# A change to a kernel

A Trainium2 kernel in raw Bass. Each change is traced through the code before it is run; then its result is given, and at the end why.

## The inputs

From the reference program:

~~~python
kernel_name = 'mk_decoder_postln_d1_seqx_r4_9b294b'
~~~

The reference program's inputs, by name, type and shape:

~~~text
x: float32 [4, 512, 256]
ctx_1024: float32 [4, 512, 256]
mask_Bx1x1xS2_ff0: float32 [4, 1, 1, 512]
L0_attn_Wq: float32 [256, 256]
L0_attn_bq: float32 [256]
L0_attn_Wk: float32 [256, 256]
L0_attn_bk: float32 [256]
L0_attn_Wv: float32 [256, 256]
L0_attn_bv: float32 [256]
L0_attn_Wg: float32 [256, 1]
L0_attn_bg: float32 [1]
L0_xattn_Wq: float32 [256, 256]
L0_xattn_bq: float32 [256]
L0_xattn_Wk: float32 [256, 256]
L0_xattn_bk: float32 [256]
L0_xattn_Wv: float32 [256, 256]
L0_xattn_bv: float32 [256]
L0_xattn_Wo: float32 [256, 256]
L0_xattn_bo: float32 [256]
L0_ffn_clip_x: float32 [1]
L0_ffn_clip_down: float32 [1]
L0_ffn_w_gate: float32 [704, 256]
L0_ffn_w_up: float32 [704, 256]
L0_ffn_w_down: float32 [256, 704]
~~~

## The kernel

This version passes the check below. Parts that the changes do not touch are left out, as marked.

~~~python
import math
from contextlib import ExitStack
import numpy as np
import concourse.bass as bass
from concourse import mybir
F32 = mybir.dt.float32
BF16 = mybir.dt.bfloat16
F16 = mybir.dt.float16
I32 = mybir.dt.int32
ALU = mybir.AluOpType
ACT = mybir.ActivationFunctionType
AX = mybir.AxisListType
P = 128
B, S, H = 4, 512, 256
NH, DH = 16, 16
I = 704
HC = H // P
CH = NH // HC
NT = S // P
GH = 4
NG = NH // GH
TG = GH * NT
VC = 32
IT = -(-I // P)
ISZ = [min(P, I - P * i) for i in range(IT)]
PARTS = 3
SPLIT_Q = (0, 1, 2, 0, 1, 0)
SPLIT_K = (0, 0, 0, 1, 1, 2)
SK = len(SPLIT_Q) * DH
SM = SK + PARTS * GH
RING = 4
MUL_KT = (0, 2)
DVE_LAG, ACT_LAG, POOL_LAG = 2, 1, 1
NP = 8
QMAX = 127.0
MAGIC = 12582912.0
LN_SHIFT = 43
EPS = 1e-5
LOW = -3.0e38
SCALE = 1.0 / math.sqrt(DH)
FT = B * S // P
TC = B * S // 512
STACK_DMAS = 2 * PARTS
class Step:
    def __init__(self, p1, shift, p2, norm, fetch, stacks):
        self.p1, self.shift, self.p2, self.norm, self.fetch, self.stacks = p1, shift, p2, norm, fetch, stacks
        self.items = [[] for _ in range(TG)]
def expand(task):
    what, rest = task[0], task[1:]
    if what in ("q", "k"):
        jobs = [(what, *rest, c) for c in range(HC)]
        return [j for job in jobs for j in (job, ("middle", *job), ("low", *job))]
    if what == "v":
        return [(what, *rest, i) for i in range(NT // 2)]
    if what == "gate":
        return [("gate", *rest, 0), ("gates", *rest), ("diagonals", *rest), ("gate", *rest, 1), ("reach", *rest)]
    if what == "pens":
        return [("pen", rest[0], t, k) for t in rest[1] for k in range(PEN_OPS)]
    if what == "lpB":
        return [("lpB", *rest, kt) for kt in range(NT)]
    if what == "residual":
        return [("x1sum", *rest, t) for t in range(NT)] + [("x1stats", *rest, t) for t in range(NT)]
    if what == "ln1":
        return [("x1", *rest, t) for t in range(NT)] + [("x1T", *rest, c) for c in range(HC)]
    if what == "wo":
        return [("c2T", *rest, c) for c in range(HC)] + [("wo", *rest, i) for i in range(NT // 2)] \
            + [("x2stats", *rest, t) for t in range(NT)]
    if what == "ln2":
        return [("x2", *rest, t) for t in range(NT)] + [("x2max", *rest)]
    if what == "wprep":
        jobs = [("wscale", *rest)]
        if rest[0] < 2:
            return jobs + [("wround", *rest, it) for it in range(IT)] + [("wturn", *rest, c) for c in range(HC)]
        return jobs + [("wround", *rest, c) for c in range(HC)] + [("wturn", *rest, i) for i in range(3)]
    return [task]
def make_plan():
    groups = [("s", 0, g) for g in range(NG)]
# ... lines 78 to 81 left out
    def add(group=None, tasks=(), at=(), fetch=(), stacks=None):
        p1 = None if group is None else groups.index(group)
        last = steps[-1] if steps else None
        if stacks is None:
            stacks = [p1 + 1] if p1 is not None and p1 + 1 < len(groups) else []
        s = Step(p1, last and last.p1, last and last.shift, last and last.p2, list(fetch), list(stacks))
        if s.shift is not None:
            at = [(0, ("shift", s.shift, 0)), (0, ("shift", s.shift, 1)), (1, ("shift", s.shift, 2)),
                  (1, ("shift", s.shift, 3)), (5, ("m", s.shift)), (6, ("load_m", s.shift))] + list(at)
        if s.norm is not None:
            at = [(2, ("last_context", s.norm)), (3, ("oT", s.norm)), (6, ("norm", s.norm))] + list(at)
        for slot, job in at:
            s.items[slot].append(job)
        for lo, hi, task in tasks:
            jobs = expand(task)
            for k, job in enumerate(jobs):
                s.items[lo + k * (hi - lo + 1) // len(jobs)].append(job)
        steps.append(s)
    add(("s", 0, 0), stacks=[2, 3], fetch=[("xT", 1), ("cT", 0), ("xres", 0), ("mask", 0), ("xres", 1), ("masks", 1)],
        tasks=[(1, 4, ("v", "s", 0)), (6, 15, ("lpB", 0))])
# ... lines 102 to 112 left out
    for b in range(2, B):
# ... lines 114 to 124 left out
        else:
            add(("c", b - 1, 0), fetch=[("xres", b), ("weights", 1)], tasks=[(2, 13, ("k", "c", b)), (2, 15, ("wprep", 0))])
            add(("c", b - 1, 1), tasks=[(2, 15, ("wprep", 1))])
            add(("c", b - 1, 2), tasks=[(7, 10, ("residual", b)), (13, 15, ("ln1", b))])
            add(("c", b - 1, 3), tasks=[(0, 4, ("q", "c", b)), (14, 14, ("x1bias", b))])
    add(("c", B - 1, 0), fetch=[("weights", 2)])
    add(("c", B - 1, 1), at=[(13, ("v", "c", B - 1, 0))])
    add(("c", B - 1, 2), at=[(4, ("v", "c", B - 1, 1))], tasks=[(8, 15, ("wo", B - 2))])
    add(("c", B - 1, 3), tasks=[(4, 12, ("ln2", B - 2))])
    add(tasks=[(2, 12, ("wprep", 2))])
    add()
    add(tasks=[(8, 15, ("wo", B - 1)), (15, 15, ("ln2", B - 1))])
    return groups, steps
PEN_OPS = 7
PROLOGUE = expand(("gate", 0)) \
# ... lines 140 to 144 left out
BANK_JOBS = ("q", "k", "v", "gate", "lpB", "x1T", "c2T", "wo", "wturn", "m", "norm")
def every_job(steps):
    return PROLOGUE + [job for s in steps for slot in s.items for job in slot]
def decoder_layer(nc, a, out):
    groups, steps = make_plan()
# ... lines 150 to 152 left out
    def last_self(b):
        return groups.index(("s", b, NG - 1))
    def last_cross(b):
        return groups.index(("c", b, NG - 1))
    with ExitStack() as whole:
        def sem(name):
            return whole.enter_context(nc.semaphore(name))
        ps = whole.enter_context(nc.psum_tensor("ps", [P, 8, 512], F32))
        MAX_BANKS, EXP_BANKS, PV_BANK, SIDE_BANKS = (0, 1), (2, 3, 4), 5, (6, 7)
        parts_d = {(x, w): nc.dram_tensor(f"parts_{x}{w}", (B, HC, PARTS, DH, CH, S), BF16, kind="Internal").ap()
                   for x in "qk" for w in "sc"}
        def sb(name, shape, dt, ctx=whole):
            return ctx.enter_context(nc.sbuf_tensor(name, shape, dt))
# ... lines 166 to 174 left out
        down_row = sb("down_row", [P, H], F32)
# ... lines 176 to 187 left out
        att = ExitStack()
        W = {n: sb("w_" + n, [P, HC, H], F32, att) for n in ("qs", "ks", "vs", "qc", "kc", "vc", "o")}
# ... lines 190 to 198 left out
        QS = sb("QS", [P, RING, GH, S], BF16, att)
        KS = sb("KS", [P, RING, GH, S], BF16, att)
# ... lines 201 to 215 left out
        penT = sb("penT", [P, len(MUL_KT), S], F32, att)
        V = {w: sb("v_" + w, [P, NT, NH, VC], F32, att) for w in "sc"}
        probs = sb("probs", [P, NP, S], F32, att)
        unused = sb("unused", [P, 2, S], BF16, att)
        mx = sb("mx", [P, 2, NT, GH], F32, att)
        mrest = sb("mrest", [P, NT, GH], F32, att)
        mparts = sb("mparts", [P, NT, PARTS, GH], BF16, att)
# ... lines 223 to 249 left out
        w_loaded = [sem(f"ffn_weight_loaded{n}") for n in range(3)]
        consts = sem("consts_made")
        biases = sem("biases_scaled")
        side_full = [sem("side_bank_full0"), sem("side_bank_full1")]
        side_free = [sem("side_bank_free0"), sem("side_bank_free1")]
        parts_made = [sem("parts_made0"), sem("parts_made1")]
        parts_stored = [sem("parts_stored0"), sem("parts_stored1")]
        pool_step = sem("pool_step")
# ... lines 258 to 264 left out
        max_done = sem("max_done")
# ... lines 266 to 269 left out
        exp_done = sem("exp_done")
# ... lines 271 to 307 left out
        y_made = sem("out_rows_made")
        out_stored = [sem("out_stored0"), sem("out_stored1")]
        def bank(u):
            return ps[:, SIDE_BANKS[u % 2], :]
        def bank_bf(u):
            return bank(u).bitcast(BF16)
        def before(eng, u):
            if u >= 2:
                eng.wait_ge(side_free[u % 2], u // 2)
        def full(eng, u):
            eng.wait_ge(side_full[u % 2], u // 2 + 1)
        def used(eng, *units):
            for bank_no in (0, 1):
                mine = [u // 2 + 1 for u in units if u % 2 == bank_no]
                if mine:
                    eng.wait_ge(side_free[bank_no], max(mine))
        def strip(t):
            return neg_abs[:, (NT - 1 - t) * P:(NT - 1 - t) * P + S]
        def norms_of(kind, b):
            return [unit[("norm", groups.index((kind, b, g)))] for g in range(NG)]
        log_kt = [kt for kt in range(NT) if kt not in MUL_KT]
        def logs(b, kt):
            return len(log_kt) * b + log_kt.index(kt) + 1
        def multiplied(n, kt):
            before_n = sum(k == "s" for k, _, _ in groups[:n])
            return GH * (len(MUL_KT) * before_n + MUL_KT.index(kt) + 1)
        slots = [(s, i) for s in steps for i in range(TG)]
        def slots_behind(lag):
            for k in range(len(slots) + lag):
                s, i = slots[k] if k < len(slots) else (None, None)
                before_s, before_i = slots[k - lag] if k >= lag else (None, None)
                yield s, i, before_s.items[before_i] if before_s else []
        def units_of(t):
            return [unit[job] for job in expand(t) if job in unit]
        def mask_row(b):
            return mask_rest[:, b - 1, :] if b else mask_row0[:, :]
        block = whole.enter_context(nc.Block())
        @block.sync
        def _(sp):
            def rows(w):
                return w.rearrange("(c p) n -> p c n", p=P)
            for what, pairs in (("gate", [(xT[:, :, :], rows(a["xT"][0])), (wg[:, :], a["Wg"]), (bg[:, :], a["bg"])]),
# ... lines 350 to 352 left out
                for dst, src in pairs:
                    sp.dma_start(dst, src).then_inc(loaded[what], 16)
            def store_parts(jobs):
                for job in jobs:
                    if job[0] == "low":
                        what, kind, b, c = job[1:]
                        w = qk_at[job[1:]]
                        sp.wait_ge(parts_made[w % 2], w // 2 + 1)
                        sp.dma_start(parts_d[(what, kind)][b, c].rearrange("a d h n -> (d h) a n"),
                                     parts[:, w % 2, :, :]).then_inc(parts_stored[w % 2], 16)
            def load_stack(n):
# ... lines 364 to 367 left out
                if n >= RING:
                    sp.wait_ge(exp_scores, TG * (n - RING + 1))
                slot, h = n % RING, GH * (g % 2)
                q_rows = parts_d[("q", kind)][b, g // 2, :, :, h:h + GH, :].rearrange("a d h n -> (a d) h n")
                for lo, hi in ((0, 3), (3, 5), (5, 6)):
                    sp.dma_start(QS[lo * DH:hi * DH, slot, :, :], q_rows[0:(hi - lo) * DH, :, :])\
                        .then_inc(stack_loaded[slot], 16)
                for part, (lo, hi) in enumerate(((0, 3), (3, 5), (5, 6))):
                    k_rows = parts_d[("k", kind)][b, g // 2, part, :, h:h + GH, :]
                    sp.dma_start(KS[lo * DH:hi * DH, slot, :, :],
                                 k_rows.unsqueeze(0).broadcast_to((hi - lo, DH, GH, S)))\
                        .then_inc(stack_loaded[slot], 16)
            first = [job for job in PROLOGUE if job[-1] == 0]
            store_parts(first)
# ... lines 382 to 389 left out
            def load_weight(n):
                src = a[("w_gate", "w_up", "w_down")[n]]
                if n == 2:
                    for c in range(HC):
                        sp.dma_start(w_raws[2][:, c * I:(c + 1) * I], src[c * P:(c + 1) * P, :])\
                            .then_inc(w_loaded[n], 16)
                else:
                    sp.dma_start(w_raw[n][:, 0:IT - 1, :], rows(src[0:P * (IT - 1), :])).then_inc(w_loaded[n], 16)
                    sp.dma_start(w_raw[n][0:ISZ[-1], IT - 1, :], src[P * (IT - 1):I, :]).then_inc(w_loaded[n], 16)
# ... lines 399 to 446 left out
        def _(pool):
            g = nc.gpsimd
            made = 0
            def const(ins):
                nonlocal made
                made += 1
                ins.then_inc(consts, 1)
                pool.wait_ge(consts, made)
# ... lines 455 to 471 left out
            def inverse_deviation():
                nonlocal norms
                norms += 1
                pool.wait_ge(var_made, norms)
                link(g.tensor_scalar(rstd[:, :], mv[:, :, 1], EPS, None, ALU.add))
                g.tensor_tensor(rstd[:, :], rstd[:, :], minus_half[:, :], ALU.pow).then_inc(rstd_made, 1)
            def link(ins):
                nonlocal chain
                chain += 1
                ins.then_inc(pool_step, 1)
                pool.wait_ge(pool_step, chain)
            def multiply(n, i):
                T = TG * n + i
                kt = i // GH
                if groups[n][2] == 0 and i % GH == 0:
                    used(pool, unit[("lpB", groups[n][1], kt)])
                pool.wait_ge(exp_done, T + 1)
                g.tensor_tensor(probs[:, T % NP, :], probs[:, T % NP, :], penT[:, MUL_KT.index(kt), :], ALU.mult)\
                    .then_inc(pen_applied, 1)
            def do(job):
                if job[0] in ("q", "k"):
                    w = qk_at[job]
                    used(pool, unit[job])
                    if w:
                        pool.wait_ge(parts_made[(w - 1) % 2], (w - 1) // 2 + 1)
                    g.tensor_tensor(rest[:, :], proj[:, w % 2, :], parts[:, w % 2, 0, :], ALU.subtract)\
                        .then_inc(rest_made, 1)
                elif job[0] == "low":
                    w = qk_at[job[1:]]
                    pool.wait_ge(middle_made, w + 1)
                    g.tensor_tensor(parts[:, w % 2, 2, :], rest[:, :], parts[:, w % 2, 1, :], ALU.subtract)\
                        .then_inc(parts_made[w % 2], 1)
                elif job[0] in ("x1stats", "x2stats") and job[2] == NT - 1:
                    inverse_deviation()
                elif job[0] == "x1bias":
                    used(pool, *[unit[("x1T", job[1], c)] for c in range(HC)])
                    pool.wait_ge(loaded["rest"], 16 * 8)
                    rows = x1[:, job[1] % 2, :, :]
                    g.tensor_tensor(rows, rows, bias_o[:, :].unsqueeze(1).broadcast_to((P, NT, H)), ALU.add)\
                        .then_inc(x1_biased, 1)
# ... lines 512 to 532 left out
        def _(act):
            s_ = nc.scalar
            def copy_out(dst, src, u):
                return s_.activation(dst, src, ACT.Copy).then_inc(side_free[u % 2], 1)
            def do(job):
                what, u = job[0], unit.get(job)
                if u is not None and what not in ("v", "wo", "norm") and job != ("wturn", 2, 2):
                    full(act, u)
                if what in ("q", "k"):
# ... lines 542 to 548 left out
                    for dst in (proj[:, w % 2, :], parts[:, w % 2, 0, :]):
                        ins = s_.activation(dst, bank(u), ACT.Identity, bias=bias_qk[:, col, c:c + 1],
                                            scale=SCALE if what == "q" else 1.0)
                    ins.then_inc(side_free[u % 2], 1)
                elif what == "middle":
                    w = qk_at[job[1:]]
                    act.wait_ge(rest_made, w + 1)
                    s_.activation(parts[:, w % 2, 1, :], rest[:, :], ACT.Copy).then_inc(middle_made, 1)
                elif what == "gate":
                    b, i = job[1:]
                    if b:
                        act.wait_ge(pen_made, b)
                    if i == 0:
                        s_.activation(z_col[:, :], bank(u)[:, 0:NT], ACT.Exp, bias=bg[:, :], scale=-1.0)\
                            .then_inc(side_free[u % 2], 1)
                    else:
                        copy_out(z_row[:, :], bank(u), u)
                elif what == "reach":
                    if job[1]:
                        act.wait_ge(pen_made, job[1])
                    act.wait_ge(gates_made, job[1] + 1)
                    s_.activation(reach[:, :], w_col[:, :], ACT.Exp, scale=math.log(S - 2.0)).then_inc(reach_exp, 1)
                elif what == "ln":
                    b = job[1]
                    act.wait_ge(pen_made, b + 1)
                    if b:
                        act.wait_ge(max_done, TG * (last_self(b - 1) + 1))
                        used(act, *units_of(("lpB", b - 1))[2:])
                    s_.activation(lp[:, :, :], pen[:, :, :], ACT.Ln, scale=2.0 ** LN_SHIFT).then_inc(lp_made, 1)
                elif what == "lpB":
                    b, kt = job[1:]
                    if b:
                        if kt in MUL_KT:
                            act.wait_ge(pen_applied, multiplied(last_self(b - 1), kt))
                        else:
                            act.wait_ge(exp_scores, TG * last_self(b - 1) + GH * (kt + 1))
                    if kt in MUL_KT:
                        s_.activation(penT[:, MUL_KT.index(kt), :], bank(u), ACT.Copy, scale=2.0 ** LN_SHIFT)\
                            .then_inc(side_free[u % 2], 1)
                    else:
                        s_.activation(lpT_hi[:, log_kt.index(kt), :], bank(u), ACT.Copy).then_inc(lp_hi_made, 1)
                elif what == "x1T":
                    copy_out(x1T[:, job[2], :], bank(u), u)
# ... lines 592 to 603 left out
                elif what == "oT":
                    n = job[1]
                    act.wait_ge(pv_done, NT * (n + 1))
                    if n:
                        full(act, unit[("norm", n - 1)])
                    s_.activation(oT[:, :], ps[:, PV_BANK, :], ACT.Copy).then_inc(o_copied, 1)
                elif what == "wturn":
                    n, i = job[1:]
# ... lines 612 to 618 left out
            def exponential(n, i):
                kind, b, g = groups[n]
                T = TG * n + i
                act.wait_ge(exp_scores, T + 1)
                if i % GH == 0 and T >= NP:
                    act.wait_ge(pv_done, (T - NP) // GH + 1)
                if kind == "c" and i == 0:
                    act.wait_ge(mask_col_made, 1)
                bias = mask_col[:, b, i // GH:i // GH + 1] if kind == "c" else 0.0
                s_.activation(probs[:, T % NP, :], ps[:, EXP_BANKS[T % 3], :], ACT.Exp, bias=bias)\
                    .then_inc(exp_done, 1)
            act.wait_ge(gate_ready, 1)
            for job in PROLOGUE:
                do(job)
            act.wait_ge(loaded["rest"], 16 * 8)
            for s, i, items in slots_behind(ACT_LAG):
                if s is not None and s.p2 is not None:
                    exponential(s.p2, i)
                for job in items:
                    do(job)
            s_.activation(sig[:, :], clips[:, :], ACT.Exp, scale=-1.0).then_inc(f_exp, 1)
            act.wait_ge(f_exp, 1)
            s_.activation(table_call[:, :], clips[:, :], ACT.Silu).then_inc(table_ready, 1)
            for c in range(TC):
                act.wait_ge(xq_turned, c + 1)
# ... lines 644 to 654 left out
            def integers(tc):
                cols = slice(tc * 512, (tc + 1) * 512)
                for i, (lo, hi) in enumerate(H_GROUPS):
                    m = ISZ[lo]
                    act.wait_ge(h_rounded, len(H_GROUPS) * (tc - 1) + i + 1)
                    s_.activation(h_int[0:m, lo:hi, cols], h_all[0:m, lo:hi, cols], ACT.Copy, bias=-MAGIC)\
                        .then_inc(h_ints, 1)
# ... lines 662 to 672 left out
        def _(dve):
# ... lines 674 to 676 left out
            def link(ins):
                nonlocal chain
                chain += 1
                ins.then_inc(dve_step, 1)
                dve.wait_ge(dve_step, chain)
            def shift_parts(n):
                m = mx[:, n % 2, :, :]
                return [lambda: v.tensor_scalar(mparts[:, :, 0, :], m, -1.0, None, ALU.mult),
                        lambda: v.scalar_tensor_tensor(mrest[:, :, :], m, -1.0, mparts[:, :, 0, :],
                                                       ALU.mult, ALU.subtract),
                        lambda: v.tensor_copy(mparts[:, :, 1, :], mrest[:, :, :]),
                        lambda: v.tensor_tensor(mparts[:, :, 2, :], mrest[:, :, :], mparts[:, :, 1, :],
                                                ALU.subtract)]
            def row_max(n, i):
                kind, b, g = groups[n]
                j, t = i // NT, i % NT
                if kind == "s" and g == 0 and i == 0:
                    dve.wait_ge(lp_made, b + 1)
                dve.wait_ge(max_scores, TG * n + i + 1)
                v.tensor_tensor_reduce(out=unused[:, i % 2, :], in0=ps[:, MAX_BANKS[i % 2], :],
                                       in1=lp[:, t, :] if kind == "s" else mask_row(b),
                                       scale=1.0, scalar=LOW, op0=ALU.add, op1=ALU.max,
                                       accum_out=mx[:, n % 2, t, j:j + 1]).then_inc(max_done, 1)
            def normalise(n):
                kind, b, g = groups[n]
                u = unit[("norm", n)]
                full(dve, u)
                if n:
                    used(dve, unit[("norm", n - 1)])
                o = bank(u).rearrange("p (t j d) -> p t j d", t=NT, j=GH)
                link(v.reciprocal(rsum[:, :, :], o[:, :, :, DH]))
                v.tensor_tensor(
                    ctxt[kind][:, :, GH * DH * g:GH * DH * (g + 1)].rearrange("p t (j d) -> p t j d", j=GH),
                    o[:, :, :, 0:DH], rsum[:, :, :].unsqueeze(3).broadcast_to((P, NT, GH, DH)), ALU.mult)\
                    .then_inc(side_free[u % 2], 1)
            def statistics(src, t):
                ins = v.bn_stats(stats[:, t, :], src[:, t, :])
                if t == NT - 1:
                    link(ins)
                    for i in range(NT):
                        ins = v.bn_aggr(mv[:, i, :], stats[:, i, :])
                    ins.then_inc(var_made, 1)
            def normal(dst, src, t, done):
                if t == 0:
                    norms[0] += 1
                    dve.wait_ge(rstd_made, norms[0])
                ins = v.tensor_scalar(dst, src, mv[:, t, 0:1], rstd[:, t:t + 1], ALU.subtract, ALU.mult)
                if t == NT - 1:
                    ins.then_inc(done, 1)
            def round_to(dst, src, inverse):
                link(v.tensor_scalar(dst, src, inverse, -QMAX - 1.0, ALU.mult, ALU.max))
                return v.tensor_scalar(dst, dst, QMAX, MAGIC, ALU.min, ALU.add)
# ... lines 729 to 774 left out
            def round_weight(n, i):
                if n and i == 0:
                    for c in range(HC):
                        full(dve, unit[("wturn", n - 1, c)])
                if n < 2:
                    m = ISZ[i]
                    r, dst, inverse = w_raw[n][0:m, i, :], w_int[0:m, i, :], w_inv[0:m, i:i + 1]
                else:
                    cols = slice(i * I, (i + 1) * I)
                    r, dst, inverse = w_raws[2][:, cols], int_rows[:, cols], w_inv[:, i:i + 1]
                    v.tensor_scalar(w_diag[:, i, :], ident_f[:, :], w_scale[:, 2 * IT + i:2 * IT + i + 1], None,
                                    ALU.mult)
                link(round_to(r, r, inverse))
                ins = v.tensor_scalar(dst, r, -MAGIC, None, ALU.add)
                if i == (IT if n < 2 else HC) - 1:
                    ins.then_inc(w_quantised, 1)
            def do(job):
# ... lines 792 to 819 left out
                elif what == "shift":
                    n, k = job[1:]
                    if k == 0:
                        dve.wait_ge(max_done, TG * (n + 1))
                        if n:
                            full(dve, unit[("m", n - 1)])
# ... lines 826 to 832 left out
                elif what == "v":
# ... lines 834 to 841 left out
                    v.tensor_tensor(V[w][:, 2 * i:2 * i + 2, :, 0:DH],
                                    bank(u).rearrange("p (t h d) -> p t h d", t=2, h=NH),
                                    bias_v[w][:, :].rearrange("p (h d) -> p h d", h=NH).unsqueeze(1)
                                    .broadcast_to((P, 2, NH, DH)), ALU.add).then_inc(side_free[u % 2], 1)
                elif what == "lpB":
                    b, kt = job[1:]
                    if kt in MUL_KT:
                        return
                    dve.wait_ge(lp_hi_made, logs(b, kt))
                    if b:
                        dve.wait_ge(exp_scores, TG * last_self(b - 1) + GH * (kt + 1))
                    k = log_kt.index(kt)
                    v.tensor_tensor(lpT_lo[:, k, :], bank(u), lpT_hi[:, k, :], ALU.subtract)\
                        .then_inc(side_free[u % 2], 1)
                elif what == "x1sum":
                    b, t = job[1:]
                    if t == 0:
# ... lines 859 to 872 left out
                elif what == "wo":
                    b, i = job[1:]
                    dve.wait_ge(x1_biased, b + 1)
                    full(dve, u)
                    rows = x1[:, b % 2, 2 * i:2 * i + 2, :]
                    v.tensor_tensor(rows, bank(u).rearrange("p (t n) -> p t n", t=2), rows, ALU.add)\
                        .then_inc(side_free[u % 2], 1)
                elif what == "x2stats":
                    b, t = job[1:]
                    used(dve, *[unit[("wo", b, i)] for i in range(NT // 2)])
# ... lines 883 to 894 left out
                    round_weight(*job[1:])
                elif job == ("wturn", 2, 2):
                    full(dve, u)
                    v.tensor_copy(down_row[:, :], bank(u)[:, 0:H]).then_inc(side_free[u % 2], 1)
            dve.wait_ge(loaded["gate"], 16 * 3)
            v.tensor_scalar(bg[:, :], bg[:, :], -1.0, None, ALU.mult).then_inc(gate_ready, 1)
            dve.wait_ge(consts, 4)
# ... lines 902 to 908 left out
            for s, i, items in slots_behind(DVE_LAG):
                if s is not None and s.p1 is not None:
                    row_max(s.p1, i)
                for job in items:
                    do(job)
            def whole_max(cols, which, dst):
                link(v.tensor_reduce(scal[:, 0:1], amax[:, cols], AX.X, ALU.max))
                v.tensor_copy(scal[:, 1:2], scal[:, 0:1]).then_inc(f_top, 1)
                dve.wait_ge(f_bank, 2 * which + 1)
                link(v.tensor_reduce(scal[0:1, 2:3], ps[0:1, 6, 0:P], AX.X, ALU.max))
                link(v.tensor_scalar(scal[0:1, 3:4], scal[0:1, 2:3], sig[0:1, which:which + 1], 1.0 / QMAX,
                                     ALU.mult, ALU.mult))
                v.tensor_copy(scal[0:1, 4:5], scal[0:1, 3:4]).then_inc(f_top, 1)
                dve.wait_ge(f_bank, 2 * which + 2)
                link(v.tensor_copy(scal[:, dst:dst + 1], ps[:, 7, 0:1]))
                link(v.reciprocal(scal[:, dst + 1:dst + 2], scal[:, dst:dst + 1]))
# ... lines 925 to 929 left out
            def quantise_x(c):
                rows = slice(c * NT, (c + 1) * NT)
                link(round_to(x_round[:, rows, :], x2[:, rows, :], scal[:, 6:7]))
                v.tensor_scalar(xq[:, rows, :], x_round[:, rows, :], -MAGIC, None, ALU.add).then_inc(xq_made, 1)
# ... lines 934 to 957 left out
            def round_h(tc):
                for lo, hi in H_GROUPS:
                    rows, cols = ISZ[lo], slice(tc * 512, (tc + 1) * 512)
                    h, ints = h_all[0:rows, lo:hi, cols], h_int[0:rows, lo:hi, cols]
                    ins = v.tensor_scalar(h, h, scal[0:rows, 8:9], MAGIC, ALU.mult, ALU.add)
                    if tc:
                        ins.then_inc(h_rounded, 1)
                    else:
                        link(ins)
                        link(v.tensor_scalar(ints, h, -MAGIC, -QMAX - 1.0, ALU.add, ALU.max))
                        v.tensor_scalar(ints, ints, QMAX, None, ALU.min).then_inc(h_clipped, 1)
            def clip_h(tc):
                for i, (lo, hi) in enumerate(H_GROUPS):
                    ints = h_int[0:ISZ[lo], lo:hi, tc * 512:(tc + 1) * 512]
                    dve.wait_ge(h_ints, len(H_GROUPS) * (tc - 1) + i + 1)
                    v.tensor_scalar(ints, ints, -QMAX - 1.0, QMAX, ALU.max, ALU.min).then_inc(h_clipped, 1)
            round_h(0)
            round_h(1)
# ... lines 976 to 998 left out
        def _(pe):
            mm, tr = nc.tensor.matmul, nc.tensor.transpose
            def do(job):
# ... lines 1002 to 1004 left out
                if what in ("q", "k"):
# ... lines 1006 to 1016 left out
                    for k in range(HC):
                        ins = mm(bank(u), W[what + kind][:, k, c * P:(c + 1) * P], src[:, k, :],
                                 start=k == 0, stop=k == HC - 1)
                    ins.then_inc(side_full[u % 2], 1)
                elif what == "v":
                    kind, b, i = job[1:]
                    if kind == "c":
                        pe.wait_ge(loaded["cT"], 16 * (b + 1))
                    products(u, i, cT if kind == "c" else xT, W["v" + kind])
                elif what == "gate":
# ... lines 1027 to 1034 left out
                    else:
                        pe.wait_ge(diagonals_made, b + 1)
                        ins = mm(bank(u), ones_f[:, :], pen_a[:, :], start=True, stop=True)
                    ins.then_inc(side_full[u % 2], 1)
                elif what == "lpB":
                    b, kt = job[1:]
                    pe.wait_ge(lp_made, b + 1)
# ... lines 1042 to 1055 left out
                elif what == "m":
                    pe.wait_ge(shift_made, job[1] + 1)
                    for t in range(NT):
                        ins = tr(bank_bf(u)[0:PARTS * GH, t * P:(t + 1) * P],
                                 mparts[:, t, :, :].rearrange("p a b -> p (a b)"), ident_b[:, :])
                    ins.then_inc(side_full[u % 2], 1)
                elif what == "last_context":
                    context(job[1], NT - 1)
                elif what == "norm":
                    pe.wait_ge(o_copied, job[1] + 1)
                    turn(u, [oT[:, t * P:(t + 1) * P] for t in range(NT)])
                elif what == "wturn":
# ... lines 1068 to 1082 left out
                        for c in range(HC):
                            ins = mm(bank(u)[:, c * P:(c + 1) * P], ones_f[:, :], w_diag[:, c, :],
                                     start=True, stop=True)
                    ins.then_inc(side_full[u % 2], 1)
            def turn(u, tiles):
                for i, x in enumerate(tiles):
                    ins = tr(bank(u)[:, i * P:(i + 1) * P], x, ident_f[:, :])
                ins.then_inc(side_full[u % 2], 1)
            def products(u, i, src, w):
                for tt in range(2):
                    for k in range(HC):
                        ins = mm(bank(u)[:, tt * H:(tt + 1) * H], src[:, k, (2 * i + tt) * P:(2 * i + tt + 1) * P],
                                 w[:, k, :], start=k == 0, stop=k == HC - 1)
                ins.then_inc(side_full[u % 2], 1)
            def max_tile(n, i):
                j, t, slot = i // NT, i % NT, n % RING
                if i == 0:
                    pe.wait_ge(stack_loaded[slot], 16 * STACK_DMAS * (n // RING + 1))
                if TG * n + i >= 2:
                    pe.wait_ge(max_done, TG * n + i - 1)
                mm(ps[:, MAX_BANKS[i % 2], :], QS[0:SK, slot, j, t * P:(t + 1) * P], KS[0:SK, slot, j, :],
                   start=True, stop=True).then_inc(max_scores, 1)
            def exp_tile(n, i):
                kind, b, g = groups[n]
                kt, j, slot, T = i // GH, i % GH, n % RING, TG * n + i
                if i == 0:
                    pe.wait_ge(shift_loaded, 16 * (n + 1))
                    if n == 0:
                        pe.wait_ge(own_rows_made, 1)
                logged = kind == "s" and kt not in MUL_KT
                if logged and g == 0 and j == 0:
                    used(pe, unit[("lpB", b, kt)])
                if T >= 3:
                    pe.wait_ge(exp_done, T - 2)
                o = ps[:, EXP_BANKS[T % 3], :]
                ins = mm(o, KS[0:SM, slot, j, kt * P:(kt + 1) * P], QS[0:SM, slot, j, :],
                         start=True, stop=not logged)
                if logged:
                    k = log_kt.index(kt)
                    mm(o, ident_h[:, :], lpT_hi[:, k, :], start=False, stop=False)
                    ins = mm(o, ident_h[:, :], lpT_lo[:, k, :], start=False, stop=True)
                ins.then_inc(exp_scores, 1)
            def context(n, kt):
                kind, b, g = groups[n]
                if kt == 0:
                    if n:
                        pe.wait_ge(o_copied, n)
                used(pe, unit[("v", kind, b, kt // 2)])
                T = TG * n + GH * kt
                if kind == "s" and kt in MUL_KT:
                    pe.wait_ge(pen_applied, multiplied(n, kt))
                else:
                    pe.wait_ge(exp_done, T + GH)
                for j in range(GH):
                    ins = mm(ps[VC * j:VC * (j + 1), PV_BANK, :], V[kind][:, kt, GH * g + j, :],
                             probs[:, (T + j) % NP, :], start=kt == 0, stop=kt == NT - 1)
                ins.then_inc(pv_done, 1)
            pe.wait_ge(loaded["gate"], 16 * 3)
            for job in PROLOGUE:
                do(job)
            pe.wait_ge(loaded["v"], 16 * 2)
            pe.wait_ge(consts, N_CONSTS)
            max_tile(0, 0)
            max_tile(0, 1)
            for s in steps:
                for i in range(TG):
                    if s.p1 is not None and TG * s.p1 + i + 2 < TG * len(groups):
                        max_tile(s.p1 + (i + 2) // TG, (i + 2) % TG)
                    if s.p2 is not None:
                        exp_tile(s.p2, i)
                        if i % GH == 2 and i > GH:
# ... lines 1154 to 1156 left out
            def move_max(which):
                pe.wait_ge(f_top, 2 * which + 1)
                tr(ps[0:1, 6, 0:P], scal[:, 1:2], ident_f[:, :]).then_inc(f_bank, 1)
                pe.wait_ge(f_top, 2 * which + 2)
                mm(ps[:, 7, 0:1], ones_f[0:1, :], scal[0:1, 4:5], start=True, stop=True).then_inc(f_bank, 1)
            move_max(0)
            def turn_x(n):
                pe.wait_ge(xq_made, n + 1)
                for c in range(HC):
                    for t in range(NT):
                        o = (c * NT + t) * P
                        ins = tr(ps[:, 4 + n, :].bitcast(BF16)[:, o:o + P], xq[:, n * NT + t, c * P:(c + 1) * P],
                                 ident_b[:, :])
                ins.then_inc(xq_turned, 1)
# ... lines 1171 to 1185 left out
            for tc in range(TC):
                pe.wait_ge(h_clipped, len(H_GROUPS) * (tc + 1))
                for q in range(NT):
                    o = ps[:, 2 * tc + q // 2, (q % 2) * H:(q % 2 + 1) * H]
# ... lines 1190 to 1194 left out
H_GROUPS = ((0, 3), (3, IT - 1), (IT - 1, IT))
N_CONSTS = 12 + PARTS
def kernel(**inputs):
# ... lines 1198 to 1203 left out
    def by_dim(w):
        return w.reshape(*w.shape[:-1], HC, CH, DH).swapaxes(-1, -2).reshape(w.shape)
    def on_rows(w):
        return np.broadcast_to(w, (P, w.shape[-1]))
    def by_partition(w):
        return w.reshape(-1, P).T
# ... lines 1210 to 1225 left out
    for name, v in arrays.items():
        v = np.ascontiguousarray(v)
        sent[f"in_{name}"] = v
        args[name] = nc.dram_tensor(f"in_{name}", v.shape, mybir.dt.from_np(v.dtype), kind="ExternalInput").ap()
    out = nc.dram_tensor("out", (B * S, H), F32, kind="ExternalOutput").ap()
# ... lines 1231 to 1234 left out
~~~

## The check

Each version is built for the chip and then run in the instruction-level simulator with its race detector on. The run must end, and the outputs must be finite and agree with the reference within bounds. A version can fail by a data race, a semaphore race, a deadlock, NaN or inf, wrong values, a read of memory that it has not written, or a refusal by the build. The simulator fills memory that was never written with NaN and refuses most reads of bytes that still belong to an earlier tile.

## Change 1, to the kernel above

~~~diff
--- before.py
+++ after.py
@@ -30,7 +30,7 @@
 SM = SK + PARTS * GH
 RING = 4
 MUL_KT = (0, 2)
-DVE_LAG, ACT_LAG, POOL_LAG = 2, 1, 1
+DVE_LAG, ACT_LAG, POOL_LAG = 3, 1, 1
 NP = 8
 QMAX = 127.0
 MAGIC = 12582912.0
@@ -90,12 +90,17 @@
                   (1, ("shift", s.shift, 3)), (5, ("m", s.shift)), (6, ("load_m", s.shift))] + list(at)
         if s.norm is not None:
             at = [(2, ("last_context", s.norm)), (3, ("oT", s.norm)), (6, ("norm", s.norm))] + list(at)
-        for slot, job in at:
-            s.items[slot].append(job)
-        for lo, hi, task in tasks:
-            jobs = expand(task)
-            for k, job in enumerate(jobs):
-                s.items[lo + k * (hi - lo + 1) // len(jobs)].append(job)
+        wanted = list(at) + [(lo + k * (hi - lo + 1) // len(expand(task)), job)
+                             for lo, hi, task in tasks for k, job in enumerate(expand(task))]
+        slot, free = 0, 0
+        for want, job in sorted(wanted, key=lambda pair: pair[0]):
+            if job[0] in BANK_JOBS:
+                slot = max(want, min(free, TG - 1), slot)
+                free = slot + 1
+                s.items[slot].append(job)
+            else:
+                slot = max(want, slot)
+                s.items[slot].append(job)
         steps.append(s)
     add(("s", 0, 0), stacks=[2, 3], fetch=[("xT", 1), ("cT", 0), ("xres", 0), ("mask", 0), ("xres", 1), ("masks", 1)],
         tasks=[(1, 4, ("v", "s", 0)), (6, 15, ("lpB", 0))])
@@ -158,7 +163,8 @@
         def sem(name):
             return whole.enter_context(nc.semaphore(name))
         ps = whole.enter_context(nc.psum_tensor("ps", [P, 8, 512], F32))
-        MAX_BANKS, EXP_BANKS, PV_BANK, SIDE_BANKS = (0, 1), (2, 3, 4), 5, (6, 7)
+        MAX_BANKS, EXP_BANKS, PV_BANK, SIDE_BANKS = (0, 1, 2), (3, 4, 5), 6, (7,)
+        NM, NE, NS = len(MAX_BANKS), len(EXP_BANKS), len(SIDE_BANKS)
         parts_d = {(x, w): nc.dram_tensor(f"parts_{x}{w}", (B, HC, PARTS, DH, CH, S), BF16, kind="Internal").ap()
                    for x in "qk" for w in "sc"}
         def sb(name, shape, dt, ctx=whole):
@@ -216,7 +222,7 @@
         penT = sb("penT", [P, len(MUL_KT), S], F32, att)
         V = {w: sb("v_" + w, [P, NT, NH, VC], F32, att) for w in "sc"}
         probs = sb("probs", [P, NP, S], F32, att)
-        unused = sb("unused", [P, 2, S], BF16, att)
+        unused = sb("unused", [P, NM, S], BF16, att)
         mx = sb("mx", [P, 2, NT, GH], F32, att)
         mrest = sb("mrest", [P, NT, GH], F32, att)
         mparts = sb("mparts", [P, NT, PARTS, GH], BF16, att)
@@ -250,8 +256,8 @@
         w_loaded = [sem(f"ffn_weight_loaded{n}") for n in range(3)]
         consts = sem("consts_made")
         biases = sem("biases_scaled")
-        side_full = [sem("side_bank_full0"), sem("side_bank_full1")]
-        side_free = [sem("side_bank_free0"), sem("side_bank_free1")]
+        side_full = [sem(f"side_bank_full{i}") for i in range(NS)]
+        side_free = [sem(f"side_bank_free{i}") for i in range(NS)]
         parts_made = [sem("parts_made0"), sem("parts_made1")]
         parts_stored = [sem("parts_stored0"), sem("parts_stored1")]
         pool_step = sem("pool_step")
@@ -308,17 +314,17 @@
         y_made = sem("out_rows_made")
         out_stored = [sem("out_stored0"), sem("out_stored1")]
         def bank(u):
-            return ps[:, SIDE_BANKS[u % 2], :]
+            return ps[:, SIDE_BANKS[u % NS], :]
         def bank_bf(u):
             return bank(u).bitcast(BF16)
         def before(eng, u):
-            if u >= 2:
-                eng.wait_ge(side_free[u % 2], u // 2)
+            if u >= NS:
+                eng.wait_ge(side_free[u % NS], u // NS)
         def full(eng, u):
-            eng.wait_ge(side_full[u % 2], u // 2 + 1)
+            eng.wait_ge(side_full[u % NS], u // NS + 1)
         def used(eng, *units):
-            for bank_no in (0, 1):
-                mine = [u // 2 + 1 for u in units if u % 2 == bank_no]
+            for bank_no in range(NS):
+                mine = [u // NS + 1 for u in units if u % NS == bank_no]
                 if mine:
                     eng.wait_ge(side_free[bank_no], max(mine))
         def strip(t):
@@ -533,7 +539,7 @@
         def _(act):
             s_ = nc.scalar
             def copy_out(dst, src, u):
-                return s_.activation(dst, src, ACT.Copy).then_inc(side_free[u % 2], 1)
+                return s_.activation(dst, src, ACT.Copy).then_inc(side_free[u % NS], 1)
             def do(job):
                 what, u = job[0], unit.get(job)
                 if u is not None and what not in ("v", "wo", "norm") and job != ("wturn", 2, 2):
@@ -549,7 +555,7 @@
                     for dst in (proj[:, w % 2, :], parts[:, w % 2, 0, :]):
                         ins = s_.activation(dst, bank(u), ACT.Identity, bias=bias_qk[:, col, c:c + 1],
                                             scale=SCALE if what == "q" else 1.0)
-                    ins.then_inc(side_free[u % 2], 1)
+                    ins.then_inc(side_free[u % NS], 1)
                 elif what == "middle":
                     w = qk_at[job[1:]]
                     act.wait_ge(rest_made, w + 1)
@@ -560,7 +566,7 @@
                         act.wait_ge(pen_made, b)
                     if i == 0:
                         s_.activation(z_col[:, :], bank(u)[:, 0:NT], ACT.Exp, bias=bg[:, :], scale=-1.0)\
-                            .then_inc(side_free[u % 2], 1)
+                            .then_inc(side_free[u % NS], 1)
                     else:
                         copy_out(z_row[:, :], bank(u), u)
                 elif what == "reach":
@@ -584,7 +590,7 @@
                             act.wait_ge(exp_scores, TG * last_self(b - 1) + GH * (kt + 1))
                     if kt in MUL_KT:
                         s_.activation(penT[:, MUL_KT.index(kt), :], bank(u), ACT.Copy, scale=2.0 ** LN_SHIFT)\
-                            .then_inc(side_free[u % 2], 1)
+                            .then_inc(side_free[u % NS], 1)
                     else:
                         s_.activation(lpT_hi[:, log_kt.index(kt), :], bank(u), ACT.Copy).then_inc(lp_hi_made, 1)
                 elif what == "x1T":
@@ -625,7 +631,7 @@
                 if kind == "c" and i == 0:
                     act.wait_ge(mask_col_made, 1)
                 bias = mask_col[:, b, i // GH:i // GH + 1] if kind == "c" else 0.0
-                s_.activation(probs[:, T % NP, :], ps[:, EXP_BANKS[T % 3], :], ACT.Exp, bias=bias)\
+                s_.activation(probs[:, T % NP, :], ps[:, EXP_BANKS[T % NE], :], ACT.Exp, bias=bias)\
                     .then_inc(exp_done, 1)
             act.wait_ge(gate_ready, 1)
             for job in PROLOGUE:
@@ -693,7 +699,7 @@
                 if kind == "s" and g == 0 and i == 0:
                     dve.wait_ge(lp_made, b + 1)
                 dve.wait_ge(max_scores, TG * n + i + 1)
-                v.tensor_tensor_reduce(out=unused[:, i % 2, :], in0=ps[:, MAX_BANKS[i % 2], :],
+                v.tensor_tensor_reduce(out=unused[:, (TG * n + i) % NM, :], in0=ps[:, MAX_BANKS[(TG * n + i) % NM], :],
                                        in1=lp[:, t, :] if kind == "s" else mask_row(b),
                                        scale=1.0, scalar=LOW, op0=ALU.add, op1=ALU.max,
                                        accum_out=mx[:, n % 2, t, j:j + 1]).then_inc(max_done, 1)
@@ -708,7 +714,7 @@
                 v.tensor_tensor(
                     ctxt[kind][:, :, GH * DH * g:GH * DH * (g + 1)].rearrange("p t (j d) -> p t j d", j=GH),
                     o[:, :, :, 0:DH], rsum[:, :, :].unsqueeze(3).broadcast_to((P, NT, GH, DH)), ALU.mult)\
-                    .then_inc(side_free[u % 2], 1)
+                    .then_inc(side_free[u % NS], 1)
             def statistics(src, t):
                 ins = v.bn_stats(stats[:, t, :], src[:, t, :])
                 if t == NT - 1:
@@ -842,7 +848,7 @@
                     v.tensor_tensor(V[w][:, 2 * i:2 * i + 2, :, 0:DH],
                                     bank(u).rearrange("p (t h d) -> p t h d", t=2, h=NH),
                                     bias_v[w][:, :].rearrange("p (h d) -> p h d", h=NH).unsqueeze(1)
-                                    .broadcast_to((P, 2, NH, DH)), ALU.add).then_inc(side_free[u % 2], 1)
+                                    .broadcast_to((P, 2, NH, DH)), ALU.add).then_inc(side_free[u % NS], 1)
                 elif what == "lpB":
                     b, kt = job[1:]
                     if kt in MUL_KT:
@@ -852,7 +858,7 @@
                         dve.wait_ge(exp_scores, TG * last_self(b - 1) + GH * (kt + 1))
                     k = log_kt.index(kt)
                     v.tensor_tensor(lpT_lo[:, k, :], bank(u), lpT_hi[:, k, :], ALU.subtract)\
-                        .then_inc(side_free[u % 2], 1)
+                        .then_inc(side_free[u % NS], 1)
                 elif what == "x1sum":
                     b, t = job[1:]
                     if t == 0:
@@ -876,7 +882,7 @@
                     full(dve, u)
                     rows = x1[:, b % 2, 2 * i:2 * i + 2, :]
                     v.tensor_tensor(rows, bank(u).rearrange("p (t n) -> p t n", t=2), rows, ALU.add)\
-                        .then_inc(side_free[u % 2], 1)
+                        .then_inc(side_free[u % NS], 1)
                 elif what == "x2stats":
                     b, t = job[1:]
                     used(dve, *[unit[("wo", b, i)] for i in range(NT // 2)])
@@ -895,7 +901,7 @@
                     round_weight(*job[1:])
                 elif job == ("wturn", 2, 2):
                     full(dve, u)
-                    v.tensor_copy(down_row[:, :], bank(u)[:, 0:H]).then_inc(side_free[u % 2], 1)
+                    v.tensor_copy(down_row[:, :], bank(u)[:, 0:H]).then_inc(side_free[u % NS], 1)
             dve.wait_ge(loaded["gate"], 16 * 3)
             v.tensor_scalar(bg[:, :], bg[:, :], -1.0, None, ALU.mult).then_inc(gate_ready, 1)
             dve.wait_ge(consts, 4)
@@ -1017,7 +1023,7 @@
                     for k in range(HC):
                         ins = mm(bank(u), W[what + kind][:, k, c * P:(c + 1) * P], src[:, k, :],
                                  start=k == 0, stop=k == HC - 1)
-                    ins.then_inc(side_full[u % 2], 1)
+                    ins.then_inc(side_full[u % NS], 1)
                 elif what == "v":
                     kind, b, i = job[1:]
                     if kind == "c":
@@ -1035,7 +1041,7 @@
                     else:
                         pe.wait_ge(diagonals_made, b + 1)
                         ins = mm(bank(u), ones_f[:, :], pen_a[:, :], start=True, stop=True)
-                    ins.then_inc(side_full[u % 2], 1)
+                    ins.then_inc(side_full[u % NS], 1)
                 elif what == "lpB":
                     b, kt = job[1:]
                     pe.wait_ge(lp_made, b + 1)
@@ -1058,7 +1064,7 @@
                     for t in range(NT):
                         ins = tr(bank_bf(u)[0:PARTS * GH, t * P:(t + 1) * P],
                                  mparts[:, t, :, :].rearrange("p a b -> p (a b)"), ident_b[:, :])
-                    ins.then_inc(side_full[u % 2], 1)
+                    ins.then_inc(side_full[u % NS], 1)
                 elif what == "last_context":
                     context(job[1], NT - 1)
                 elif what == "norm":
@@ -1083,24 +1089,25 @@
                         for c in range(HC):
                             ins = mm(bank(u)[:, c * P:(c + 1) * P], ones_f[:, :], w_diag[:, c, :],
                                      start=True, stop=True)
-                    ins.then_inc(side_full[u % 2], 1)
+                    ins.then_inc(side_full[u % NS], 1)
             def turn(u, tiles):
                 for i, x in enumerate(tiles):
                     ins = tr(bank(u)[:, i * P:(i + 1) * P], x, ident_f[:, :])
-                ins.then_inc(side_full[u % 2], 1)
+                ins.then_inc(side_full[u % NS], 1)
             def products(u, i, src, w):
                 for tt in range(2):
                     for k in range(HC):
                         ins = mm(bank(u)[:, tt * H:(tt + 1) * H], src[:, k, (2 * i + tt) * P:(2 * i + tt + 1) * P],
                                  w[:, k, :], start=k == 0, stop=k == HC - 1)
-                ins.then_inc(side_full[u % 2], 1)
+                ins.then_inc(side_full[u % NS], 1)
             def max_tile(n, i):
                 j, t, slot = i // NT, i % NT, n % RING
                 if i == 0:
                     pe.wait_ge(stack_loaded[slot], 16 * STACK_DMAS * (n // RING + 1))
-                if TG * n + i >= 2:
-                    pe.wait_ge(max_done, TG * n + i - 1)
-                mm(ps[:, MAX_BANKS[i % 2], :], QS[0:SK, slot, j, t * P:(t + 1) * P], KS[0:SK, slot, j, :],
+                T = TG * n + i
+                if T >= NM:
+                    pe.wait_ge(max_done, T - NM + 1)
+                mm(ps[:, MAX_BANKS[T % NM], :], QS[0:SK, slot, j, t * P:(t + 1) * P], KS[0:SK, slot, j, :],
                    start=True, stop=True).then_inc(max_scores, 1)
             def exp_tile(n, i):
                 kind, b, g = groups[n]
@@ -1112,9 +1119,9 @@
                 logged = kind == "s" and kt not in MUL_KT
                 if logged and g == 0 and j == 0:
                     used(pe, unit[("lpB", b, kt)])
-                if T >= 3:
-                    pe.wait_ge(exp_done, T - 2)
-                o = ps[:, EXP_BANKS[T % 3], :]
+                if T >= NE:
+                    pe.wait_ge(exp_done, T - NE + 1)
+                o = ps[:, EXP_BANKS[T % NE], :]
                 ins = mm(o, KS[0:SM, slot, j, kt * P:(kt + 1) * P], QS[0:SM, slot, j, :],
                          start=True, stop=not logged)
                 if logged:
@@ -1142,12 +1149,12 @@
                 do(job)
             pe.wait_ge(loaded["v"], 16 * 2)
             pe.wait_ge(consts, N_CONSTS)
-            max_tile(0, 0)
-            max_tile(0, 1)
+            for i in range(NM):
+                max_tile(0, i)
             for s in steps:
                 for i in range(TG):
-                    if s.p1 is not None and TG * s.p1 + i + 2 < TG * len(groups):
-                        max_tile(s.p1 + (i + 2) // TG, (i + 2) % TG)
+                    if s.p1 is not None and TG * s.p1 + i + NM < TG * len(groups):
+                        max_tile(s.p1 + (i + NM) // TG, (i + NM) % TG)
                     if s.p2 is not None:
                         exp_tile(s.p2, i)
                         if i % GH == 2 and i > GH:
~~~

### Trace

1. The diff, hunk by hunk.
- `DVE_LAG` goes from 2 to 3; `ACT_LAG` and `POOL_LAG` stay 1.
- The placement loop in `add` now collects `at` and `tasks`, sorts them by wanted slot, and gives each job in `BANK_JOBS` a slot of its own, capped by `min(free, TG - 1)`.
- Banks: max tiles 0-2 (were 0, 1), exp tiles 3-5 (were 2-4), PV 6 (was 5), side bank 7 only (were 6, 7). `NM, NE, NS` = 3, 3, 1.
- `unused` grows to `NM` rows, which adds 1024 bytes per partition.
- `side_full` and `side_free` become lists of one; `bank`, `before`, `full`, `used` and the increments use `NS`.
- `row_max` and `max_tile` index by `T % NM`; `exp_tile` and `exponential` by `T % NE`.
- The PE prefetches `NM` = 3 max tiles.

2. Max ring. Tile T writes bank T % 3 after `pe.wait_ge(max_done, T - NM + 1)`. T = 3 waits for 1, so tile 0 has been read; T = 17 (group 1, i = 1) goes to bank 2 and waits for 15, so tile 14, also in bank 2, has been read. `row_max` uses the same global index, which matters because 16 is not a multiple of 3. The out row `unused[:, T % 3, :]` is written only by VectorE. The last prefetch is stopped by `TG * s.p1 + i + NM < TG * len(groups)`. This ring closes.

3. Exp ring. T = 3 waits for `exp_done` >= 1, the old count `T - 2` with NE = 3. Only the bank numbers move, and reader and writer agree.

4. Fixed banks later. `move_max` writes `ps[0:1, 6, 0:P]` and `ps[:, 7, 0:1]`, and `turn_x` uses 4 + n. Bank 6 was last written by the last context and read by `oT`; the PE's `norm` waits for `o_copied`. `f_top` comes from VectorE after its whole job loop, and VectorE's last norms read bank 7 there. The printed lines order these.

5. Does the new placement change the unit numbering? The old order within a step was by slot, `at` before tasks. The sort is stable on the wanted slot over `list(at)` followed by the tasks, and `slot` never decreases. The global order is therefore the same, and only slots move later.

6. DVE lag against prefetch. VectorE runs the items of slot j after `row_max` of slot j + 3, whose max tile the PE issues at the start of its slot j. A PE item in slot j may thus wait on a VectorE item of slot j without a cycle. For `m` at slot 5, the shifts of slot 1 run after row_max(4), which was issued at slot 1. Lag 3 matches NM = 3.

7. `last_context` at wanted slot 2 must precede `exp_tile(7)`, since exponential(4) waits `pv_done` for it. In the printed step with `("q", "c", b)` at 0-4, the first q takes slot 0, `last_context` 2, the second q 2, `oT` 3. Nothing pushes them past 5 there.

8. What does one side bank require of two consecutive units read by ScalarE? Unit u + 1 needs `eng.wait_ge(side_free[0], u + 1)` on the PE, so ScalarE must first copy unit u. ScalarE's loop is `slots_behind(ACT_LAG)`: at position k it runs `exponential(s.p2, i)` for slot k, then the items of slot k - 1. So a unit in slot j is copied only after the exponential of slot j + 1, which waits `act.wait_ge(exp_scores, T + 1)`. The PE issues that exp_tile at the head of its slot j + 1. With units in slots j and j + 1, the PE has issued exp_tile(j + 1) before waiting, and all is well. Two ScalarE-read units in one slot would be a cycle while p2 is active.

9. Can two bank jobs share a slot? The line is `slot = max(want, min(free, TG - 1), slot)`. Once `free` is 16, the cap gives 15 again. Which step packs the end? The printed step is `add(("c", b - 1, 2), tasks=[(7, 10, ("residual", b)), (13, 15, ("ln1", b))])`. `expand(("ln1", b))` gives 4 `x1` and 2 `x1T` jobs, six in all, over 3 slots: 13 + k * 3 // 6 = 13, 13, 14, 14, 15, 15. Both `x1T` jobs want 15, and `"x1T"` is in `BANK_JOBS`. The first: slot 15, free = 16. The second: max(15, min(16, 15), 15) = 15. Both land in slot 15.

10. Following that step, b = 3. The PE at slot 15 writes x1T c = 0 as unit u into bank 7, then takes unit u + 1, which needs `side_free[0]` >= u + 1. That increment comes from ScalarE's `copy_out(x1T[:, job[2], :], bank(u), u)`, an item of slot 15. ScalarE reaches it at the next position, slot 0 of the step `("c", b - 1, 3)`, after `exponential(s.p2, 0)`. That step's p2 is the previous step's `shift`, the group of step ("c", 2, 1), so it is not None. The exponential waits for `exp_scores` of the group's tile 0. The only increment is `exp_tile(s.p2, 0)`, in the PE's next step, behind the blocked x1T c = 1. The PE waits on ScalarE and ScalarE on the PE. Before the change the two units lay in banks 6 and 7, and c = 1 waited only for unit u - 1 from an earlier slot.

11. Does the PE really call `before` for `x1T`? The head of its `do` is left out. `before` is defined for that purpose, and `if u >= NS` shows that it guards refilling. Were it skipped, one bank would be overwritten while ScalarE reads it, which also fails. Nothing else can free unit u: ScalarE is its only printed reader.

12. Other packed ends. `("wo", ...)` over 8-15 gives 8 jobs in 8 slots, bank jobs at 8-11; `lpB` over 6-15 is spread at 6, 8, 11, 13. These close. Several steps are left out (make_plan) and could only add an earlier cycle of this kind.

13. Weighing. The bank rings, the lag and the late banks hold on the printed lines. The cap at slot 15 with a single side bank leaves a certain wait cycle between TensorE and ScalarE at the two `x1T` units of batch 3, on every schedule, since both queues wait in program order. No earlier race is visible. The forecast is a run that stops in deadlock.

Verdict before the run: it deadlocks (chance of passing: 3 in 100).

### Result

The version deadlocked.

~~~text
DeadlockException: Deadlock detected!
simulate(): machine quiescent with 7 timeline(s) still parked — deadlock:
  Core 0: PE waits for ACT, ACT waits for PE.
  Core 0: PE is stuck at I-8673 (EventSemaphore, just before kernel.py:1095): side_bank_free0 (Sem116) is 136 and must be >= 137. ACT I-2457 (Activation, kernel.py:542) would add 1, but comes 2 instructions after I-2454, where ACT is stuck; 30 more instructions would add to it.
  Core 0: ACT is stuck at I-2454 (EventSemaphore, just before kernel.py:634): scores_for_exp (Sem136) is 400 and must be >= 401. PE I-8682 (Matmult, kernel.py:1125) would add 1, but comes 7 instructions after I-8673, where PE is stuck; 111 more instructions would add to it.
  Core 0: SP is stuck at I-406 (DMACopy, kernel.py:367): parts_made0 (Sem117) is 15 and must be >= 16. PL I-950 (TensorTensor, kernel.py:508) would add 1, but comes 2 instructions after I-947, where PL is stuck.
  Core 0: PL is stuck at I-947 (EventSemaphore, just before kernel.py:503): side_bank_free0 (Sem116) is 136 and must be >= 139. ACT I-2457 (Activation, kernel.py:542) would add 1, but comes 2 instructions after I-2454, where ACT is stuck; 30 more instructions would add to it.
  Core 0: DVE is stuck at I-4750 (CustomDveAnt, kernel.py:702): scores_for_max (Sem131) is 435 and must be >= 436. PE I-8679 (Matmult, kernel.py:1110) would add 1, but comes 5 instructions after I-8673, where PE is stuck; 76 more instructions would add to it.
~~~

## Trying a fix

Steps 9 and 10 found it. TensorE, stuck before line 1095 in `turn`, needs `side_bank_free0` 137 and sees 136, ScalarE's pending `copy_out`; ScalarE needs `scores_for_exp` 401, tile 0 of group 25. The second `x1T` needs its own slot: spreading `ln1` from 12 gives 14 and 15.

~~~diff
--- before.py
+++ after.py
@@ -131,5 +131,5 @@
             add(("c", b - 1, 0), fetch=[("xres", b), ("weights", 1)], tasks=[(2, 13, ("k", "c", b)), (2, 15, ("wprep", 0))])
             add(("c", b - 1, 1), tasks=[(2, 15, ("wprep", 1))])
-            add(("c", b - 1, 2), tasks=[(7, 10, ("residual", b)), (13, 15, ("ln1", b))])
+            add(("c", b - 1, 2), tasks=[(7, 10, ("residual", b)), (12, 15, ("ln1", b))])
             add(("c", b - 1, 3), tasks=[(0, 4, ("q", "c", b)), (14, 14, ("x1bias", b))])
     add(("c", B - 1, 0), fetch=[("weights", 2)])
~~~

Six jobs over slots 12 to 15 land at 12, 12, 13, 14, 14, 15, so the `x1T` units take 14 and 15. TensorE issues `exp_tile` 15 before the second unit waits, so ScalarE can reach the first copy. VectorE's slot 14 item needs only a max tile issued at that slot's head. Job order and unit numbers stay. The remaining risk is a later fault, in the last cross groups or the reused banks, that the stop hid. Chance of passing: 82 in 100.

The patched version passed the check.

The run confirms that two slots for the `x1T` units break the cycle, and no second fault showed; the patched version was not run on a chip. The patch cures the fault at this step and keeps the whole change; it gives up only the later start of `ln1`. The cap `min(free, TG - 1)` stays, and can still put two bank jobs in slot 15 if another range is set so late.

## Why change 1 failed

The rule that decides the case comes from the code: with one side bank, no second unit may follow in the same slot as a unit whose release needs a ScalarE item of that slot, if the next slot has an exponential. The second unit may be emptied by either engine. Two banks protected these lines in the passing kernel, where the second `x1T` unit waited only for the unit before the first. A chip would hang as well (not run): both queues block on those semaphore waits.

The trace in hindsight. The forecast was right, by the real cause, and steps 8 to 10 decided it. The message bears out the group in step 10: the blocked step has p1 26, so the next step's p2 is 25. DVE's 436 = 16·27 + 4 fits as well: the last prefetched max tile is 26·16 + 15 + 3 = 434, which makes a count of 435.

Step 11 rested on the left-out head of the PE's `do`; PE's wait on `side_bank_free0` settles that `before` is applied. Step 12 left unprinted steps of `make_plan` open; no earlier cycle stopped the run, and the patched version passed with those steps untouched.

To carry over. When a bank ring shrinks to one and jobs are spread over slots with a cap at the last slot, compute every job's slot and look for two bank jobs in the capped slot; then check whether the engine that frees the bank first waits for work queued behind the second job.
